# A change to a kernel

A Trainium2 kernel in Tile for eight cores. Each change is traced through the code before it is run; then its result is given, and at the end why.

## The inputs

From the reference program:

~~~python
kernel_name = 'mk_macaron_d1_jaxref_r8_64c3c9'
_drawn_inputs = setup_float32
def setup_float32(seed: int=0):
    np.random.seed(seed)
    _w = jnp.asarray
    def _L0_attn_setup():
        import jax, jax.numpy as jnp
        import numpy as np
        import math
        DIM = 128
        HEADS = 16
        DIM_K = DIM // HEADS
        SEQ = 256
        def _rope_tables(seq_len, dim):
            pos = jnp.arange(seq_len, dtype=jnp.float32)[:, None]
            freqs = jnp.exp(jnp.arange(0, dim, 2, dtype=jnp.float32) * (-math.log(10000.0) / dim))
            ang = pos * freqs
            return (jnp.cos(ang), jnp.sin(ang))
        def _apply_rope(x, cos, sin):
            even = x[..., ::2]
            odd = x[..., 1::2]
            return jnp.concatenate([even * cos - odd * sin, even * sin + odd * cos], axis=-1)
        key = jax.random.key(0)
        ks = jax.random.split(key, 6)
        B, S, D = (2, SEQ, DIM)
        scale = 1.0 / math.sqrt(D)
        return {'x': jax.random.normal(ks[0], (B, S, D), dtype=jnp.float32), 'wq': jax.random.normal(ks[1], (D, D), dtype=jnp.float32) * scale, 'wk': jax.random.normal(ks[2], (D, D), dtype=jnp.float32) * scale, 'wv': jax.random.normal(ks[3], (D, D), dtype=jnp.float32) * scale, 'wo_w': jax.random.normal(ks[4], (D, D), dtype=jnp.float32) * scale, 'wo_b': jax.random.normal(ks[5], (D,), dtype=jnp.float32) * 0.01}
    _L0_attn_in = _L0_attn_setup()
    def _L0_ffn_setup():
        import jax, jax.numpy as jnp
        import numpy as np
        E = 16
        K = 4
        B, S, H, I = (4, 128, 128, 256)
        key = jax.random.key(0)
        k0, k1, k2, k3 = jax.random.split(key, 4)
        scale = 0.02
        return {'hidden_states': jax.random.normal(k0, (B, S, H), jnp.float32), 'router_w': jax.random.normal(k1, (H, E), jnp.float32) * scale, 'router_b': jnp.zeros((E,), jnp.float32), 'w1': jax.random.normal(k2, (E, H, I), jnp.float32) * scale, 'b1': jnp.zeros((E, I), jnp.float32), 'w2': jax.random.normal(k3, (E, I, H), jnp.float32) * scale, 'b2': jnp.zeros((E, H), jnp.float32)}
    _L0_ffn_in = _L0_ffn_setup()
    _d = {'L0_attn_x': _L0_attn_in['x'], 'L0_attn_wq': _L0_attn_in['wq'], 'L0_attn_wk': _L0_attn_in['wk'], 'L0_attn_wv': _L0_attn_in['wv'], 'L0_attn_wo_w': _L0_attn_in['wo_w'], 'L0_attn_wo_b': _L0_attn_in['wo_b'], 'L0_ffn_router_w': _L0_ffn_in['router_w'], 'L0_ffn_router_b': _L0_ffn_in['router_b'], 'L0_ffn_w1': _L0_ffn_in['w1'], 'L0_ffn_b1': _L0_ffn_in['b1'], 'L0_ffn_w2': _L0_ffn_in['w2'], 'L0_ffn_b2': _L0_ffn_in['b2']}
    _x0 = _d['L0_attn_x']
    _d['L0_attn_x'] = jax.random.normal(jax.random.fold_in(jax.random.key(0), 1), (1, 2048, 128), dtype=_x0.dtype)
    del _x0
    return _d
def setup_float32(seed=0):
    import zlib
    import numpy as np
    out = dict(_drawn_inputs(seed))
    spreads = {'L0_ffn_router_b': (0.0, 0.1), 'L0_ffn_b1': (0.0, 0.8), 'L0_ffn_b2': (0.0, 0.1)}
    factors = {'L0_attn_wo_b': 4.698, 'L0_ffn_w1': 2.998, 'L0_ffn_w2': 2.694}
    for name, (base, spread) in spreads.items():
        noise = np.random.default_rng([zlib.crc32(name.encode()), seed]).standard_normal(out[name].shape)
        drawn = base * np.exp(spread * noise) if base else spread * noise
        out[name] = jnp.asarray(drawn.astype(out[name].dtype))
    for name, factor in factors.items():
        out[name] = (out[name] * factor).astype(out[name].dtype)
    return out
def setup_inputs():
    return {k: jnp.asarray(v).astype(jnp.bfloat16) for k, v in setup_float32(0).items()}
~~~

## The kernel

This version passes the check below.

~~~python
import math
import ml_dtypes
import numpy as np
import concourse.bass as bass
from concourse import mybir
BF = mybir.dt.bfloat16
F32 = mybir.dt.float32
U32 = mybir.dt.uint32
ALU = mybir.AluOpType
ACTF = mybir.ActivationFunctionType
AX = mybir.AxisListType
E, I, H = 16, 256, 128
NH, DK = 16, 8
KC = 128 + NH * 9
GROUPS = [list(range(8))]
NP_BF = ml_dtypes.bfloat16
def input_shard_spec():
    return {"L0_attn_x": (None, ("core_a", "core_b", "hbm"), None)}
def _rope_table():
    pos = np.arange(2048, dtype=np.float32)[:, None]
    freqs = np.exp(np.arange(0, 128, 2, dtype=np.float32) * (-math.log(10000.0) / 128)).astype(np.float32)
    ang = (pos * freqs).astype(np.float32)
    cos, sin = np.cos(ang), np.sin(ang)
    out = np.zeros((8, 128, 2, 256), np.float32)
    for r in range(8):
        for t in range(2):
            rows = r * 256 + 2 * np.arange(128) + t
            for half in range(2):
                out[r, half * 64:(half + 1) * 64, 0, t * 128:(t + 1) * 128] = cos[rows].T
                out[r, half * 64:(half + 1) * 64, 1, t * 128:(t + 1) * 128] = sin[rows].T
    return out.reshape(8, 128, 512)
def _consts():
    ident = np.eye(128, dtype=np.float32)
    mask = np.zeros((128, 4), np.float32)
    mask[np.arange(128), (np.arange(128) // 8) % 4] = 1.0
    iota = np.tile(np.arange(16, dtype=np.uint32), (128, 4)).view(np.float32)
    return np.concatenate([ident, mask, iota], axis=1)
def kernel(tc, ins, outs):
    nc = tc.nc
    x_in = ins["L0_attn_x"]
    rope_dram = nc.inline_tensor(_rope_table(), name="rope_tab")
    const_dram = nc.inline_tensor(_consts(), name="const_tab")
    ind_dram = nc.inline_tensor(np.repeat(np.eye(16), 128, axis=1).astype(NP_BF), name="ind_tab")
    from contextlib import ExitStack
    with ExitStack() as ctx:
        P = ctx.enter_context(tc.sbuf_pool(name="persist", bufs=1))
        W = ctx.enter_context(tc.sbuf_pool(name="work", bufs=2))
        HB = ctx.enter_context(tc.sbuf_pool(name="hid", bufs=6))
        SM = ctx.enter_context(tc.sbuf_pool(name="small", bufs=4))
        PB = ctx.enter_context(tc.sbuf_pool(name="probs", bufs=4))
        PS = ctx.enter_context(tc.psum_pool(name="ps", bufs=3))
        PA = ctx.enter_context(tc.psum_pool(name="pa", bufs=1))
        x_bf = P.tile([128, 2, H], BF, name="x_bf")
        cst = P.tile([128, 196], F32, name="cst")
        ident = cst[:, 0:128]
        maskj = cst[:, 128:132]
        iota4 = cst[:, 132:196].bitcast(U32).rearrange("p (j e) -> p j e", j=4)
        b1p = P.tile([128, I], BF, name="b1p")
        ind = P.tile([128, 16 * 128], BF, name="ind")
        warm = P.tile([128, 512], BF, name="warm")
        econ = P.tile([128, 3], F32, name="econ")
        nhalf = P.tile([128, 1], F32, name="nhalf")
        w1 = [P.tile([128, 4, I], BF, name=f"w1_{j}") for j in range(4)]
        w2 = [P.tile([128, 4, I], BF, name=f"w2_{j}") for j in range(4)]
        rw = P.tile([128, E], BF, name="rw")
        rb = P.tile([128, E], BF, name="rb")
        b2r = P.tile([16, H], BF, name="b2r")
        wraw = P.tile([128, 4, 128], BF, name="wraw")
        wob = P.tile([128, H], BF, name="wob")
        rope = P.tile([128, 2, 256], F32, name="rope")
        nc.vector.memset(warm[:], 0.0)
        nc.vector.memset(b1p[:], 0.0)
        nc.vector.memset(ind[:], 0.0)
        nc.gpsimd.memset(nhalf[:], -0.5)
        nc.gpsimd.memset(econ[:], math.e)
        def load_w1(j, eng):
            eng.dma_start(out=w1[j][:], in_=ins["L0_ffn_w1"][4 * j:4 * j + 4, :, :].rearrange("e h i -> h e i"))
        def load_w2(j, eng):
            eng.dma_start(out=w2[j][:], in_=ins["L0_ffn_w2"][4 * j:4 * j + 4, :, :].rearrange("e (p c) h -> p e (c h)", c=2))
        def row(ap, n):
            return ap.rearrange("(o e) -> o e", o=1).broadcast_to([128, n])
        pid = nc.partition_id()
        nc.sync.dma_start(out=x_bf[:], in_=x_in[0, :, :].rearrange("(p t) h -> p t h", t=2))
        nc.scalar.dma_start(out=cst[:], in_=const_dram[:, :])
        load_w1(0, nc.sync)
        nc.scalar.dma_start(out=b1p[0:16, :], in_=ins["L0_ffn_b1"][:, :])
        nc.sync.dma_start(out=rw[:], in_=ins["L0_ffn_router_w"][:, :])
        nc.scalar.dma_start(out=ind[0:16, :], in_=ind_dram[:, :])
        nc.sync.dma_start(out=rb[:], in_=row(ins["L0_ffn_router_b"][:], E))
        nc.scalar.preload_act_table(ACTF.Gelu)
        load_w1(1, nc.sync)
        load_w2(0, nc.sync)
        nc.sync.dma_start(out=b2r[:], in_=ins["L0_ffn_b2"][:, :])
        load_w1(2, nc.sync)
        load_w2(1, nc.sync)
        load_w1(3, nc.sync)
        load_w2(2, nc.sync)
        load_w2(3, nc.sync)
        nc.scalar.dma_start(out=wraw[:, 0, :], in_=ins["L0_attn_wq"][:, :])
        nc.scalar.dma_start(out=wraw[:, 1, :], in_=ins["L0_attn_wk"][:, :])
        nc.sync.dma_start(out=wraw[:, 2, :], in_=ins["L0_attn_wv"][:, :])
        nc.sync.dma_start(out=wraw[:, 3, :], in_=ins["L0_attn_wo_w"][:, :])
        nc.sync.dma_start(out=rope[:].rearrange("p a b -> p (a b)"), in_=rope_dram[bass.ds(pid, 1), :, :].rearrange("o p f -> (o p) f"))
        nc.sync.dma_start(out=wob[:], in_=row(ins["L0_attn_wo_b"][:], H))
        pool_slot = [nc.gpsimd.compute_val((nc.gpsimd.partition_id() + (i + 1)) % 8) if False else (nc.gpsimd.partition_id() + (i + 1)) % 8 for i in range(7)]
        wps = PS.tile([128, 512], F32, tag="sc", name="wps")
        for _ in range(7):
            nc.tensor.matmul(wps[:], lhsT=warm[:, 0:128], rhs=warm[:], start=True, stop=True)
        identb = P.tile([128, 128], BF, name="identb")
        def ln_stats(src):
            st = SM.tile([128, 6], F32, tag="st", name="st")
            nc.vector.bn_stats(out=st[:], in_=src)
            mv = SM.tile([128, 2], F32, tag="mv", name="mv")
            nc.vector.bn_aggr(out=mv[:], in_=st[:])
            rs = SM.tile([128, 1], F32, tag="rs", name="rs")
            ve = SM.tile([128, 1], F32, tag="ve", name="ve")
            nc.vector.tensor_scalar_add(ve[:], mv[:, 1:2], 1e-5)
            nc.gpsimd.tensor_tensor(out=rs[:], in0=ve[:], in1=nhalf[:], op=ALU.pow)
            return mv, rs
        def ln_apply(src, dst, mv, rs):
            nc.vector.tensor_scalar(out=dst, in0=src, scalar1=mv[:, 0:1], scalar2=rs[:], op0=ALU.subtract, op1=ALU.mult)
        rwf = P.tile([128, E], F32, name="rwf")
        class Moe:
            def __init__(self, t, xs, nm):
                self.t, self.xs, self.nm = t, xs, f"{nm}{t}"
                self.early = nm == "a"
                self.hT = {}
                self.hp = {}
                self.xT = P.tile([128, H], BF, name=f"xT{self.nm}")
            def pre(self):
                mv, rs = ln_stats(self.xs)
                yield
                xn = W.tile([128, H], F32, tag="xn", name="xn")
                ln_apply(self.xs, xn[:], mv, rs)
                ch = PA.tile([128, 512], F32, tag=f"pa{self.t}", name="ch")
                pt, pl, pc, pb = ch[:, 0:128], ch[:, 128:144], ch[0:16, 144:272], ch[:, 272:400]
                nc.tensor.transpose(out=pt, in_=xn[:], identity=ident)
                nc.vector.tensor_copy(out=self.xT[:], in_=pt)
                xTf = W.tile([128, H], F32, tag="xTf", name="xTf")
                if self.early:
                    nc.scalar.copy(out=xTf[:], in_=pt)
                else:
                    nc.vector.tensor_copy(out=xTf[:], in_=pt)
                yield
                nc.tensor.matmul(pl, lhsT=xTf[:], rhs=rwf[:], start=True, stop=True)
                lg = SM.tile([128, E], F32, tag="lg", name="lg")
                nc.vector.tensor_tensor(out=lg[:], in0=pl, in1=rb[:], op=ALU.add)
                v8 = SM.tile([128, 8], F32, tag="v8", name="v8")
                nc.vector.max(out=v8[:], in_=lg[:])
                z = SM.tile([128, 3], F32, tag="z", name="z")
                nc.vector.tensor_tensor(out=z[:], in0=v8[:, 1:4], in1=v8[:, 0:1].broadcast_to([128, 3]), op=ALU.subtract)
                ez = P.tile([128, 4], F32, name=f"ez{self.nm}")
                nc.gpsimd.memset(ez[:, 0:1], 1.0)
                nc.gpsimd.tensor_tensor(out=ez[:, 1:4], in0=econ[:], in1=z[:], op=ALU.pow)
                i8 = SM.tile([128, 8], U32, tag="i8", name="i8")
                nc.vector.max_index(out=i8[:], in_max=v8[:], in_values=lg[:])
                eq = SM.tile([128, 4, E], F32, tag="eq", name="eq")
                nc.vector.tensor_tensor(out=eq[:], in0=iota4, in1=i8[:, 0:4].unsqueeze(2).broadcast_to([128, 4, E]), op=ALU.is_equal)
                ssum = SM.tile([128, 1], F32, tag="ssum", name="ssum")
                nc.vector.tensor_reduce(out=ssum[:], in_=ez[:], axis=AX.X, op=ALU.add)
                eqw = SM.tile([128, 4, E], F32, tag="eqw", name="eqw")
                nc.vector.tensor_tensor(out=eqw[:], in0=eq[:], in1=ez[:].unsqueeze(2).broadcast_to([128, 4, E]), op=ALU.mult)
                ri = SM.tile([128, 1], F32, tag="ri", name="ri")
                nc.vector.reciprocal(out=ri[:], in_=ssum[:])
                em = SM.tile([128, E], F32, tag="em", name="em")
                nc.vector.tensor_reduce(out=em[:], in_=eqw[:].rearrange("p j e -> p e j"), axis=AX.X, op=ALU.add)
                self.cw = P.tile([128, E], F32, name=f"cw{self.nm}")
                nc.vector.tensor_scalar(out=self.cw[:], in0=em[:], scalar1=ri[:], scalar2=0.5, op0=ALU.mult, op1=ALU.mult)
                yield
                nc.tensor.transpose(out=pc, in_=self.cw[:], identity=ident)
                cT = SM.tile([16, 128], BF, tag="cT", name="cT")
                nc.vector.tensor_copy(out=cT[:], in_=pc)
                yield
                nc.tensor.matmul(pb, lhsT=cT[:], rhs=b2r[:], start=True, stop=True)
                self.acc = [P.tile([128, H], F32, name=f"acc{self.nm}_{k}") for k in range(2)]
                nc.vector.tensor_tensor(out=self.acc[0][:], in0=pb, in1=self.xs, op=ALU.add)
                self.po = PA.tile([128, 2, 2, H], F32, tag=f"pa{self.t}", name="po")
                yield
            def bias(self, u):
                hp = PS.tile([128, 2, 4, 128], F32, tag="sc", name="hp")
                for c in range(2):
                    nc.tensor.matmul(hp[:, c, :, :], lhsT=b1p[:].rearrange("e (p c) -> e c p", c=2)[:, c, :],
                                     rhs=ind[:, u * 512:(u + 1) * 512], start=True, stop=True, skip_group_check=True)
                self.hp[u] = hp
            def l1(self, u):
                if u not in self.hp:
                    self.bias(u)
                hp = self.hp.pop(u)
                for c in range(2):
                    for ee in range(4):
                        wt = w1[u][:, ee, :].rearrange("h (p c) -> h c p", c=2)
                        nc.tensor.matmul(hp[:, c, ee, :], lhsT=wt[:, c, :], rhs=self.xT[:], start=False, stop=True,
                                         skip_group_check=True)
                hT = HB.tile([128, 2, 4, 128], BF, tag="hT", name="hT")
                nc.scalar.activation(out=hT[:].rearrange("p c e n -> p (c e n)"), in_=hp[:].rearrange("p c e n -> p (c e n)"), func=ACTF.Gelu)
                self.hT[u] = hT
            def l2(self, u):
                hT = self.hT.pop(u)
                for k in range(2):
                    po = self.po[:, k, :, :]
                    for e2 in range(2):
                        ee = 2 * k + e2
                        for c in range(2):
                            nc.tensor.matmul(po[:, e2, :], lhsT=hT[:, c, ee, :], rhs=w2[u][:, ee, c * 128:(c + 1) * 128],
                                             start=(c == 0), stop=(c == 1))
                    for e2 in range(2):
                        e = 4 * u + 2 * k + e2
                        if e == 1:
                            nc.vector.tensor_scalar(out=self.acc[1][:], in0=po[:, e2, :], scalar1=self.cw[:, e:e + 1], scalar2=None, op0=ALU.mult)
                        else:
                            nc.vector.scalar_tensor_tensor(out=self.acc[e2][:], in0=po[:, e2, :], scalar=self.cw[:, e:e + 1], in1=self.acc[e2][:],
                                                           op0=ALU.mult, op1=ALU.add)
            def final(self, dst):
                nc.vector.tensor_tensor(out=dst, in0=self.acc[0][:], in1=self.acc[1][:], op=ALU.add)
        def step(g, n=1):
            for _ in range(n):
                next(g, None)
        wT = P.tile([128, 6, 128], BF, name="wT")
        def prep_weights():
            pw = PS.tile([128, 4, 128], BF, tag="sc", name="pw")
            for i in range(4):
                nc.tensor.transpose(out=pw[:, i, :], in_=wraw[:, i, :], identity=identb[:])
            yield
            for i in range(2):
                pt = pw[:, i, :].rearrange("p (e two) -> p two e", two=2)
                for half in range(2):
                    nc.scalar.copy(out=wT[:, 2 * i, 64 * half:64 * half + 64], in_=pt[:, half, :])
                nc.scalar.mul(wT[:, 2 * i + 1, 0:64], pt[:, 1, :], -1.0)
                nc.scalar.copy(out=wT[:, 2 * i + 1, 64:128], in_=pt[:, 0, :])
            nc.scalar.copy(out=wT[:, 4:6, :], in_=pw[:, 2:4, :])
        x1 = [P.tile([128, H], F32, name=f"x1_{t}") for t in range(2)]
        kv_own = [P.tile([128, KC], BF, name=f"kv_own{t}") for t in range(2)]
        kv_rem = [P.tile([128, 8, KC], BF, name=f"kv_rem{t}") for t in range(2)]
        kv_ord = [P.tile([128, 7, KC], BF, name=f"kv_ord{t}") for t in range(2)]
        qm = P.tile([128, 2, 4, 128], BF, name="qm")
        for t in range(2):
            nc.gpsimd.memset(kv_own[t][:, 128:KC], 1.0)
        def heads(ap, d):
            return ap.rearrange("p (h d) -> p h d", h=NH)
        def qkv(t, cc):
            mv, rs = ln_stats(x1[t][:])
            xn = W.tile([128, H], BF, tag="xnb", name="xnb")
            ln_apply(x1[t][:], xn[:], mv, rs)
            ps = PS.tile([128, 2, 512], F32, tag="sc", name="qkvps")
            pt = ps[:, 0, 0:64].bitcast(BF)
            pk = ps[:, 0, 128:384].rearrange("p (a n) -> p a n", a=2)
            pv_ = ps[:, 0, 384:512]
            pq = ps[:, 1, 0:256].rearrange("p (a n) -> p a n", a=2)
            nc.tensor.transpose(out=pt, in_=xn[:], identity=identb[:])
            xT2 = W.tile([128, H], BF, tag="xT2", name="xT2")
            nc.vector.tensor_copy(out=xT2[:], in_=pt)
            yield
            for ab in range(2):
                nc.tensor.matmul(pk[:, ab, :], lhsT=wT[:, 2 + ab, :], rhs=xT2[:], start=True, stop=True)
            nc.tensor.matmul(pv_, lhsT=xT2[:], rhs=wT[:, 4, :], start=True, stop=True)
            for ab in range(2):
                nc.tensor.matmul(pq[:, ab, :], lhsT=wT[:, ab, :], rhs=xT2[:], start=True, stop=True)
            nc.scalar.copy(out=heads(kv_own[t][:, 128:KC], 9)[:, :, 0:8], in_=heads(pv_, 8))
            t1 = W.tile([128, 2, 128], F32, tag="t1", name="t1")
            nc.vector.tensor_tensor(out=t1[:], in0=pk, in1=rope[:, :, t * 128:(t + 1) * 128], op=ALU.mult)
            nc.vector.tensor_tensor(out=kv_own[t][:, 0:128], in0=t1[:, 0, :], in1=t1[:, 1, :], op=ALU.add)
            recv = cc.sems[t]
            inc = cc.remote_dma_broadcast_einops(kv_rem[t][:], kv_own[t][:], remote_sem=recv, repeat="R p f -> S p R f")
            cc.wait_inc(recv, inc, acquire=[kv_rem[t][:]])
            t2 = W.tile([128, 2, 128], F32, tag="t2", name="t2")
            nc.vector.tensor_tensor(out=t2[:], in0=pq, in1=rope[:, :, t * 128:(t + 1) * 128], op=ALU.mult)
            qT = W.tile([128, 128], BF, tag="qT", name="qT")
            nc.vector.tensor_tensor(out=qT[:], in0=t2[:, 0, :], in1=t2[:, 1, :], op=ALU.add)
            for j in range(4):
                nc.vector.tensor_scalar(out=qm[:, t, j, :], in0=qT[:], scalar1=maskj[:, j:j + 1], scalar2=None, op0=ALU.mult)
            yield
        def reorder(t):
            for i in range(7):
                nc.gpsimd.tensor_copy(out=kv_ord[t][:, i, :], in_=kv_rem[t][:, bass.ds(pool_slot[i], 1), :].rearrange("p o f -> p (o f)"))
        scale = 1.0 / math.sqrt(DK)
        att = [P.tile([128, H], BF, name=f"att{t}") for t in range(2)]
        x2 = [P.tile([128, H], F32, name=f"x2_{t}") for t in range(2)]
        xw = [P.tile([128, H], F32, name=f"xw_{t}") for t in range(2)]
        class Attn:
            lag = []
            def __init__(self, qt):
                self.qt = qt
                self.pv = PA.tile([128, NH, 9], F32, tag=f"pa{qt}", name="pv")
                self.n = 0
            def half(self, src):
                half, kT, vv = self.n % 2, src[:, 0:128], heads(src[:, 128:KC], 9)
                first, last = self.n == 0, self.n == 31
                self.n += 1
                sc = PS.tile([128, 2, 4, 128], F32, tag="sc", name="sc")
                for gg in range(2):
                    g = 2 * half + gg
                    nc.tensor.matmul(sc[:, gg, :, :], lhsT=kT[32 * g:32 * g + 32, :], rhs=qm[32 * g:32 * g + 32, self.qt, :, :], start=True, stop=True)
                pr = PB.tile([128, 8, 128], BF, tag="pr", name="pr")
                nc.scalar.activation(out=pr[:], in_=sc[:].rearrange("p a b c -> p (a b) c"), func=ACTF.Exp, scale=scale)
                def pv():
                    for hh in range(8):
                        h = 8 * half + hh
                        nc.tensor.matmul(self.pv[:, h, :], lhsT=pr[:, hh, :], rhs=vv[:, h, :], start=(first and hh == 0), stop=(last and hh == 7), skip_group_check=True)
                Attn.lag.append(pv)
                while len(Attn.lag) > 2:
                    Attn.lag.pop(0)()
            @staticmethod
            def drain():
                while Attn.lag:
                    Attn.lag.pop(0)()
        def post(qt, at):
            pv = at.pv
            rc = SM.tile([128, NH], F32, tag="rc", name="rc")
            nc.vector.reciprocal(out=rc[:], in_=pv[:, :, 8])
            nc.vector.tensor_tensor(out=heads(att[qt][:], 8), in0=pv[:, :, 0:8], in1=rc[:].unsqueeze(2).broadcast_to([128, NH, DK]), op=ALU.mult)
            yield
            ps = PA.tile([128, 512], F32, tag=f"pa{qt}", name="wops")
            pt, po = ps[:, 0:64].bitcast(BF), ps[:, 64:192]
            nc.tensor.transpose(out=pt, in_=att[qt][:], identity=identb[:])
            aT = W.tile([128, H], BF, tag="aT", name="aT")
            nc.vector.tensor_copy(out=aT[:], in_=pt)
            yield
            nc.tensor.matmul(po, lhsT=aT[:], rhs=wT[:, 5, :], start=True, stop=True)
            nc.vector.tensor_tensor(out=x2[qt][:], in0=po, in1=xw[qt][:], op=ALU.add)
            yield
        ET = mybir.EngineType
        ctx.enter_context(tc.manual_schedule(engines={ET.PE, ET.Activation, ET.Pool, ET.SP}))
        mA, mB = (Moe(t, x_bf[:, t, :], "a") for t in range(2))
        gA, gB = mA.pre(), mB.pre()
        mA.bias(0)
        mA.bias(1)
        step(gA)
        step(gB)
        step(gA)
        step(gB)
        nc.vector.tensor_copy(out=rwf[:], in_=rw[:])
        mA.l1(0)
        step(gA)
        mA.l1(1)
        step(gB)
        nc.vector.tensor_copy(out=identb[:], in_=ident)
        mA.l1(2)
        mA.l1(3)
        mB.l1(0)
        step(gA)
        mB.bias(1)
        step(gA)
        mA.l2(0)
        mB.l1(1)
        step(gB)
        mA.l2(1)
        step(gB)
        mB.l1(2)
        pw = prep_weights()
        mA.l2(2)
        mB.l1(3)
        mA.l2(3)
        step(pw)
        mA.final(x1[0][:])
        step(pw)
        with tc.collective(replica_groups=GROUPS, shared_outs=[kv_rem[0][:], kv_rem[1][:]], sems=2) as cc:
            qA, qB = (qkv(t, cc) for t in range(2))
            mB.l2(0)
            mB.l2(1)
            step(qA)
            mB.l2(2)
            step(qA)
            mB.l2(3)
            mB.final(x1[1][:])
            a0 = Attn(0)
            a0.half(kv_own[0])
            a0.half(kv_own[0])
            step(qB)
            reorder(0)
            step(qB)
            reorder(1)
        for t in range(2):
            nc.vector.tensor_tensor(out=xw[t][:], in0=x1[t][:], in1=wob[:], op=ALU.add)
        for i in range(7):
            a0.half(kv_ord[0][:, i, :])
            a0.half(kv_ord[0][:, i, :])
        a0.half(kv_own[1])
        a0.half(kv_own[1])
        for i in range(7):
            a0.half(kv_ord[1][:, i, :])
            a0.half(kv_ord[1][:, i, :])
        a1 = Attn(1)
        mA, mB = (Moe(t, x2[t][:], "b") for t in range(2))
        def rest(m, t, at):
            yield from post(t, at)
            yield from m.pre()
        rA, rB = rest(mA, 0, a0), rest(mB, 1, a1)
        srcs = [kv_own[0][:], kv_own[1][:]] + [kv_ord[t][:, i, :] for t in range(2) for i in range(7)]
        for i, src in enumerate(srcs):
            a1.half(src)
            a1.half(src)
            if i >= 1:
                step(rA)
        for _ in rA:
            pass
        mA.bias(0)
        Attn.drain()
        mA.l1(0)
        y = [P.tile([128, H], BF, name=f"y{t}") for t in range(2)]
        yall = P.tile([128, 8, 2, H], BF, name="yall")
        with tc.collective(replica_groups=GROUPS, shared_outs=[yall[:]], sems=2) as cc:
            def send(t):
                inc = cc.remote_dma_broadcast_einops(yall[:, :, t, :], y[t][:], remote_sem=cc.sems[t], repeat="R p f -> S p R f")
                cc.wait_inc(cc.sems[t], inc, acquire=[yall[:, :, t, :]])
            step(rB)
            mA.l1(1)
            step(rB)
            mA.l2(0)
            step(rB)
            mA.l1(2)
            step(rB)
            mA.l2(1)
            mA.l1(3)
            step(rB)
            mA.l2(2)
            mB.bias(0)
            mB.l1(0)
            step(rB)
            mA.l2(3)
            mB.l1(1)
            mB.l1(2)
            step(rB)
            mA.final(y[0][:])
            send(0)
            step(rB)
            mB.l2(0)
            mB.l1(3)
            mB.l2(1)
            mB.l2(2)
            mB.l2(3)
            mB.final(y[1][:])
            send(1)
        nc.sync.dma_start(out=outs[0][0, :, :].rearrange("(r p t) h -> p r (t h)", r=8, t=2), in_=yall[:].rearrange("p r t h -> p r (t h)"))
~~~

## The check

Each version is built for the chip and then run in the instruction-level simulator with its race detector on. The run must end, and the outputs must be finite and agree with the reference within bounds. A version can fail by a data race, a semaphore race, a deadlock, NaN or inf, wrong values, a read of memory that it has not written, or a refusal by the build. The simulator fills memory that was never written with NaN and refuses most reads of bytes that still belong to an earlier tile. Tile gives a tile its slot at its first write; tiles of one tag take their slots in the order in which the code first writes them, while other ready work may be reordered; a deadlock over slots is found when the kernel is built.

## Change 1, to the kernel above

~~~diff
--- before.py
+++ after.py
@@ -1,5 +1,4 @@
 import math
-import ml_dtypes
 import numpy as np
 import concourse.bass as bass
 from concourse import mybir
@@ -13,7 +12,6 @@
 NH, DK = 16, 8
 KC = 128 + NH * 9
 GROUPS = [list(range(8))]
-NP_BF = ml_dtypes.bfloat16
 def input_shard_spec():
     return {"L0_attn_x": (None, ("core_a", "core_b", "hbm"), None)}
 def _rope_table():
@@ -40,7 +38,6 @@
     x_in = ins["L0_attn_x"]
     rope_dram = nc.inline_tensor(_rope_table(), name="rope_tab")
     const_dram = nc.inline_tensor(_consts(), name="const_tab")
-    ind_dram = nc.inline_tensor(np.repeat(np.eye(16), 128, axis=1).astype(NP_BF), name="ind_tab")
     from contextlib import ExitStack
     with ExitStack() as ctx:
         P = ctx.enter_context(tc.sbuf_pool(name="persist", bufs=1))
@@ -56,7 +53,7 @@
         maskj = cst[:, 128:132]
         iota4 = cst[:, 132:196].bitcast(U32).rearrange("p (j e) -> p j e", j=4)
         b1p = P.tile([128, I], BF, name="b1p")
-        ind = P.tile([128, 16 * 128], BF, name="ind")
+        ind = [P.tile([128, 4, 128], BF, name=f"ind{u}") for u in range(4)]
         warm = P.tile([128, 512], BF, name="warm")
         econ = P.tile([128, 3], F32, name="econ")
         nhalf = P.tile([128, 1], F32, name="nhalf")
@@ -70,7 +67,6 @@
         rope = P.tile([128, 2, 256], F32, name="rope")
         nc.vector.memset(warm[:], 0.0)
         nc.vector.memset(b1p[:], 0.0)
-        nc.vector.memset(ind[:], 0.0)
         nc.gpsimd.memset(nhalf[:], -0.5)
         nc.gpsimd.memset(econ[:], math.e)
         def load_w1(j, eng):
@@ -85,7 +81,6 @@
         load_w1(0, nc.sync)
         nc.scalar.dma_start(out=b1p[0:16, :], in_=ins["L0_ffn_b1"][:, :])
         nc.sync.dma_start(out=rw[:], in_=ins["L0_ffn_router_w"][:, :])
-        nc.scalar.dma_start(out=ind[0:16, :], in_=ind_dram[:, :])
         nc.sync.dma_start(out=rb[:], in_=row(ins["L0_ffn_router_b"][:], E))
         nc.scalar.preload_act_table(ACTF.Gelu)
         load_w1(1, nc.sync)
@@ -96,13 +91,15 @@
         load_w1(3, nc.sync)
         load_w2(2, nc.sync)
         load_w2(3, nc.sync)
-        nc.scalar.dma_start(out=wraw[:, 0, :], in_=ins["L0_attn_wq"][:, :])
-        nc.scalar.dma_start(out=wraw[:, 1, :], in_=ins["L0_attn_wk"][:, :])
+        for u in range(4):
+            nc.scalar.copy(out=ind[u][:], in_=ident[:, 4 * u:4 * u + 4].unsqueeze(2).broadcast_to([128, 4, 128]))
+        nc.sync.dma_start(out=wraw[:, 0, :], in_=ins["L0_attn_wq"][:, :])
+        nc.sync.dma_start(out=wraw[:, 1, :], in_=ins["L0_attn_wk"][:, :])
         nc.sync.dma_start(out=wraw[:, 2, :], in_=ins["L0_attn_wv"][:, :])
         nc.sync.dma_start(out=wraw[:, 3, :], in_=ins["L0_attn_wo_w"][:, :])
         nc.sync.dma_start(out=rope[:].rearrange("p a b -> p (a b)"), in_=rope_dram[bass.ds(pid, 1), :, :].rearrange("o p f -> (o p) f"))
         nc.sync.dma_start(out=wob[:], in_=row(ins["L0_attn_wo_b"][:], H))
-        pool_slot = [nc.gpsimd.compute_val((nc.gpsimd.partition_id() + (i + 1)) % 8) if False else (nc.gpsimd.partition_id() + (i + 1)) % 8 for i in range(7)]
+        pool_slot = [(nc.gpsimd.partition_id() + (i + 1)) % 8 for i in range(7)]
         wps = PS.tile([128, 512], F32, tag="sc", name="wps")
         for _ in range(7):
             nc.tensor.matmul(wps[:], lhsT=warm[:, 0:128], rhs=warm[:], start=True, stop=True)
@@ -127,12 +124,12 @@
                 self.hT = {}
                 self.hp = {}
                 self.xT = P.tile([128, H], BF, name=f"xT{self.nm}")
-            def pre(self):
+            def pre(self, ps):
                 mv, rs = ln_stats(self.xs)
                 yield
                 xn = W.tile([128, H], F32, tag="xn", name="xn")
                 ln_apply(self.xs, xn[:], mv, rs)
-                ch = PA.tile([128, 512], F32, tag=f"pa{self.t}", name="ch")
+                ch = ps or PA.tile([128, 512], F32, tag=f"pa{self.t}", name="ch")
                 pt, pl, pc, pb = ch[:, 0:128], ch[:, 128:144], ch[0:16, 144:272], ch[:, 272:400]
                 nc.tensor.transpose(out=pt, in_=xn[:], identity=ident)
                 nc.vector.tensor_copy(out=self.xT[:], in_=pt)
@@ -174,13 +171,12 @@
                 nc.tensor.matmul(pb, lhsT=cT[:], rhs=b2r[:], start=True, stop=True)
                 self.acc = [P.tile([128, H], F32, name=f"acc{self.nm}_{k}") for k in range(2)]
                 nc.vector.tensor_tensor(out=self.acc[0][:], in0=pb, in1=self.xs, op=ALU.add)
-                self.po = PA.tile([128, 2, 2, H], F32, tag=f"pa{self.t}", name="po")
                 yield
             def bias(self, u):
                 hp = PS.tile([128, 2, 4, 128], F32, tag="sc", name="hp")
                 for c in range(2):
                     nc.tensor.matmul(hp[:, c, :, :], lhsT=b1p[:].rearrange("e (p c) -> e c p", c=2)[:, c, :],
-                                     rhs=ind[:, u * 512:(u + 1) * 512], start=True, stop=True, skip_group_check=True)
+                                     rhs=ind[u][:], start=True, stop=True, skip_group_check=True)
                 self.hp[u] = hp
             def l1(self, u):
                 if u not in self.hp:
@@ -196,20 +192,19 @@
                 self.hT[u] = hT
             def l2(self, u):
                 hT = self.hT.pop(u)
-                for k in range(2):
-                    po = self.po[:, k, :, :]
-                    for e2 in range(2):
-                        ee = 2 * k + e2
-                        for c in range(2):
-                            nc.tensor.matmul(po[:, e2, :], lhsT=hT[:, c, ee, :], rhs=w2[u][:, ee, c * 128:(c + 1) * 128],
-                                             start=(c == 0), stop=(c == 1))
-                    for e2 in range(2):
-                        e = 4 * u + 2 * k + e2
-                        if e == 1:
-                            nc.vector.tensor_scalar(out=self.acc[1][:], in0=po[:, e2, :], scalar1=self.cw[:, e:e + 1], scalar2=None, op0=ALU.mult)
-                        else:
-                            nc.vector.scalar_tensor_tensor(out=self.acc[e2][:], in0=po[:, e2, :], scalar=self.cw[:, e:e + 1], in1=self.acc[e2][:],
-                                                           op0=ALU.mult, op1=ALU.add)
+                po = PA.tile([128, 4, H], F32, tag=f"pa{u % 2}", name="po")
+                for ee in range(4):
+                    for c in range(2):
+                        nc.tensor.matmul(po[:, ee, :], lhsT=hT[:, c, ee, :], rhs=w2[u][:, ee, c * 128:(c + 1) * 128],
+                                         start=(c == 0), stop=(c == 1))
+                for ee in range(4):
+                    e = 4 * u + ee
+                    acc = self.acc[ee % 2]
+                    if e == 1:
+                        nc.vector.tensor_scalar(out=acc[:], in0=po[:, ee, :], scalar1=self.cw[:, e:e + 1], scalar2=None, op0=ALU.mult)
+                    else:
+                        nc.vector.scalar_tensor_tensor(out=acc[:], in0=po[:, ee, :], scalar=self.cw[:, e:e + 1], in1=acc[:],
+                                                       op0=ALU.mult, op1=ALU.add)
             def final(self, dst):
                 nc.vector.tensor_tensor(out=dst, in0=self.acc[0][:], in1=self.acc[1][:], op=ALU.add)
         def step(g, n=1):
@@ -231,8 +226,8 @@
         x1 = [P.tile([128, H], F32, name=f"x1_{t}") for t in range(2)]
         kv_own = [P.tile([128, KC], BF, name=f"kv_own{t}") for t in range(2)]
         kv_rem = [P.tile([128, 8, KC], BF, name=f"kv_rem{t}") for t in range(2)]
-        kv_ord = [P.tile([128, 7, KC], BF, name=f"kv_ord{t}") for t in range(2)]
-        qm = P.tile([128, 2, 4, 128], BF, name="qm")
+        kv_ord = [[P.tile([128, KC], BF, name=f"kv_ord{t}_{i}") for i in range(7)] for t in range(2)]
+        qm = [P.tile([128, 4, 128], BF, name=f"qm{t}") for t in range(2)]
         for t in range(2):
             nc.gpsimd.memset(kv_own[t][:, 128:KC], 1.0)
         def heads(ap, d):
@@ -267,11 +262,11 @@
             qT = W.tile([128, 128], BF, tag="qT", name="qT")
             nc.vector.tensor_tensor(out=qT[:], in0=t2[:, 0, :], in1=t2[:, 1, :], op=ALU.add)
             for j in range(4):
-                nc.vector.tensor_scalar(out=qm[:, t, j, :], in0=qT[:], scalar1=maskj[:, j:j + 1], scalar2=None, op0=ALU.mult)
+                nc.vector.tensor_scalar(out=qm[t][:, j, :], in0=qT[:], scalar1=maskj[:, j:j + 1], scalar2=None, op0=ALU.mult)
             yield
         def reorder(t):
             for i in range(7):
-                nc.gpsimd.tensor_copy(out=kv_ord[t][:, i, :], in_=kv_rem[t][:, bass.ds(pool_slot[i], 1), :].rearrange("p o f -> p (o f)"))
+                nc.gpsimd.tensor_copy(out=kv_ord[t][i][:], in_=kv_rem[t][:, bass.ds(pool_slot[i], 1), :].rearrange("p o f -> p (o f)"))
         scale = 1.0 / math.sqrt(DK)
         att = [P.tile([128, H], BF, name=f"att{t}") for t in range(2)]
         x2 = [P.tile([128, H], F32, name=f"x2_{t}") for t in range(2)]
@@ -289,7 +284,7 @@
                 sc = PS.tile([128, 2, 4, 128], F32, tag="sc", name="sc")
                 for gg in range(2):
                     g = 2 * half + gg
-                    nc.tensor.matmul(sc[:, gg, :, :], lhsT=kT[32 * g:32 * g + 32, :], rhs=qm[32 * g:32 * g + 32, self.qt, :, :], start=True, stop=True)
+                    nc.tensor.matmul(sc[:, gg, :, :], lhsT=kT[32 * g:32 * g + 32, :], rhs=qm[self.qt][32 * g:32 * g + 32, :, :], start=True, stop=True)
                 pr = PB.tile([128, 8, 128], BF, tag="pr", name="pr")
                 nc.scalar.activation(out=pr[:], in_=sc[:].rearrange("p a b c -> p (a b) c"), func=ACTF.Exp, scale=scale)
                 def pv():
@@ -303,14 +298,14 @@
             def drain():
                 while Attn.lag:
                     Attn.lag.pop(0)()
-        def post(qt, at):
+        def post(qt, at, ps):
             pv = at.pv
             rc = SM.tile([128, NH], F32, tag="rc", name="rc")
             nc.vector.reciprocal(out=rc[:], in_=pv[:, :, 8])
             nc.vector.tensor_tensor(out=heads(att[qt][:], 8), in0=pv[:, :, 0:8], in1=rc[:].unsqueeze(2).broadcast_to([128, NH, DK]), op=ALU.mult)
             yield
-            ps = PA.tile([128, 512], F32, tag=f"pa{qt}", name="wops")
-            pt, po = ps[:, 0:64].bitcast(BF), ps[:, 64:192]
+            ps = ps or PA.tile([128, 512], F32, tag=f"pa{qt}", name="wops")
+            pt, po = ps[:, 400:464].bitcast(BF), ps[:, 272:400]
             nc.tensor.transpose(out=pt, in_=att[qt][:], identity=identb[:])
             aT = W.tile([128, H], BF, tag="aT", name="aT")
             nc.vector.tensor_copy(out=aT[:], in_=pt)
@@ -321,7 +316,7 @@
         ET = mybir.EngineType
         ctx.enter_context(tc.manual_schedule(engines={ET.PE, ET.Activation, ET.Pool, ET.SP}))
         mA, mB = (Moe(t, x_bf[:, t, :], "a") for t in range(2))
-        gA, gB = mA.pre(), mB.pre()
+        gA, gB = mA.pre(None), mB.pre(None)
         mA.bias(0)
         mA.bias(1)
         step(gA)
@@ -372,20 +367,21 @@
         for t in range(2):
             nc.vector.tensor_tensor(out=xw[t][:], in0=x1[t][:], in1=wob[:], op=ALU.add)
         for i in range(7):
-            a0.half(kv_ord[0][:, i, :])
-            a0.half(kv_ord[0][:, i, :])
+            a0.half(kv_ord[0][i])
+            a0.half(kv_ord[0][i])
         a0.half(kv_own[1])
         a0.half(kv_own[1])
         for i in range(7):
-            a0.half(kv_ord[1][:, i, :])
-            a0.half(kv_ord[1][:, i, :])
+            a0.half(kv_ord[1][i])
+            a0.half(kv_ord[1][i])
         a1 = Attn(1)
         mA, mB = (Moe(t, x2[t][:], "b") for t in range(2))
         def rest(m, t, at):
-            yield from post(t, at)
-            yield from m.pre()
+            ps = PS.tile([128, 512], F32, tag="sc", name="chain") if t else None
+            yield from post(t, at, ps)
+            yield from m.pre(ps)
         rA, rB = rest(mA, 0, a0), rest(mB, 1, a1)
-        srcs = [kv_own[0][:], kv_own[1][:]] + [kv_ord[t][:, i, :] for t in range(2) for i in range(7)]
+        srcs = [kv_own[0][:], kv_own[1][:]] + [kv_ord[t][i][:] for t in range(2) for i in range(7)]
         for i, src in enumerate(srcs):
             a1.half(src)
             a1.half(src)
@@ -397,11 +393,11 @@
         Attn.drain()
         mA.l1(0)
         y = [P.tile([128, H], BF, name=f"y{t}") for t in range(2)]
-        yall = P.tile([128, 8, 2, H], BF, name="yall")
-        with tc.collective(replica_groups=GROUPS, shared_outs=[yall[:]], sems=2) as cc:
+        yall = [P.tile([128, 8, H], BF, name=f"yall{t}") for t in range(2)]
+        with tc.collective(replica_groups=GROUPS, shared_outs=[yall[0][:], yall[1][:]], sems=2) as cc:
             def send(t):
-                inc = cc.remote_dma_broadcast_einops(yall[:, :, t, :], y[t][:], remote_sem=cc.sems[t], repeat="R p f -> S p R f")
-                cc.wait_inc(cc.sems[t], inc, acquire=[yall[:, :, t, :]])
+                inc = cc.remote_dma_broadcast_einops(yall[t][:], y[t][:], remote_sem=cc.sems[t], repeat="R p f -> S p R f")
+                cc.wait_inc(cc.sems[t], inc, acquire=[yall[t][:]])
             step(rB)
             mA.l1(1)
             step(rB)
@@ -430,4 +426,5 @@
             mB.l2(3)
             mB.final(y[1][:])
             send(1)
-        nc.sync.dma_start(out=outs[0][0, :, :].rearrange("(r p t) h -> p r (t h)", r=8, t=2), in_=yall[:].rearrange("p r t h -> p r (t h)"))
+        for t in range(2):
+            nc.sync.dma_start(out=outs[0][0, :, :].rearrange("(r p t) h -> t p r h", r=8, t=2)[t], in_=yall[t][:])
~~~

### Trace

**Step 1. The hunks in order.**
- The `ml_dtypes` import, `NP_BF` and the inline table `ind_dram` go.
- `ind` becomes four tiles `ind{u}` of [128, 4, 128] BF; its memset and its DMA go.
- Four `nc.scalar.copy` fill `ind[u]` from `ident`; the two `wraw` loads move from the scalar to the sync queue; `pool_slot` loses its dead branch.
- `pre` takes `ps`, and `ch = ps or PA.tile(... tag=f"pa{self.t}")`. The `self.po` allocation at the end of `pre` goes.
- `bias` reads `ind[u][:]`.
- `l2` allocates `po` on every call under `tag=f"pa{u % 2}"`, [128, 4, H] F32.
- `kv_ord` and `qm` become lists of tiles, with matching index changes.
- `post` takes `ps`; `pt` moves to columns 400:464 and `po` to 272:400.
- `gA, gB = mA.pre(None), mB.pre(None)`; `rest` gives t=1 a tile of tag `sc`.
- `yall` becomes two tiles, with one output DMA per t.

**Step 2. The new `ind` tiles.** Does every row that the bias matmul contracts have a written value? The matmul reads all 128 partitions of `b1p` and `ind[u]`. The copy writes all 128 partitions: `ident[:, 4*u:4*u+4].unsqueeze(2).broadcast_to([128, 4, 128])`. For u=0, row 1 is 1 in block 1 and 0 elsewhere; for u=3, row 15 is 1 in block 3. Rows 16 to 127 are 0 in columns 0 to 15 of the identity. The values equal the old `np.repeat(np.eye(16), 128, axis=1)` blocks. `cst` is loaded by the scalar-queue DMA that precedes the copies, and Tile places the wait. A ScalarE copy from F32 to BF in SBUF is legal, and 0 and 1 are exact. This place is sound.

**Step 3. `qm`, `kv_ord`, `yall`.** `qm[t][:, j, :]` for j=0..3 fills [128, 4, 128]; the read `qm[self.qt][32 * g:32 * g + 32, :, :]` streams 512 columns, as before. `kv_ord[t][i]` is written whole by `reorder` and read as `src[:, 0:128]` and `src[:, 128:KC]`, the way `kv_own[0]` already is. For `yall[t]`, [128, 8, H] meets the view `"(r p t) h -> t p r h"` at index t, shape [128, 8, 128]. Shapes agree, and each acquire covers a whole tile.

**Step 4. PSUM space.** Tag `sc` has 3 slots of 2×4×128×4 = 4096 bytes, 6 banks. `pa0` and `pa1` have one slot each of 4×128×4 = 2048 bytes, 1 bank each. The total stays at 8 banks, with no growth.

**Step 5. The tags of `l2` in the first phase.** The old `po` of Moe A lived in `pa0` and that of Moe B in `pa1`, each allocated at the end of its own `pre`. The new tag follows u, so Moe A's `l2(1)` takes `pa1`, the slot of Moe B's `ch`. Is that `ch` finished by then?

The yields of `pre` divide it so: call 1 does `ln_stats`; call 2 transposes into `pt` and copies; call 3 does the `pl` matmul and the router arithmetic; call 4 transposes `cw` into `pc` and copies `cT`; call 5 runs `nc.tensor.matmul(pb, lhsT=cT[:], rhs=b2r[:], ...)` and adds `pb` into `acc[0]`.

The calls in the main sequence, which the diff does not alter:
- gA 1, gB 1, gA 2, gB 2. The `ch` of A is first written in `pa0`, the `ch` of B in `pa1`.
- `mA.l1(0)`, gA 3, `mA.l1(1)`, gB 3.
- `mA.l1(2)`, `mA.l1(3)`, `mB.l1(0)`, gA 4, `mB.bias(1)`, gA 5.
- `mA.l2(0)`: u=0, tag `pa0`. The `ch` of A had its last access in gA 5, so the slot can pass.
- `mB.l1(1)`, gB 4.
- `mA.l2(1)`: u=1, tag `pa1`. The `ch` of B is still to be written and read by gB 5.
- gB 5: matmul into `pb = ch[:, 272:400]` of the same tile.

**Step 6. Can the order be rescued by rescheduling?** The first write of `po` in `mA.l2(1)` is a TensorE matmul. It needs the only slot of `pa1`, which is freed when all accessors of B's `ch` are done. One of these is the `pb` matmul, also on TensorE and written after `mA.l2(1)`. The line `tc.manual_schedule(engines={ET.PE, ET.Activation, ET.Pool, ET.SP})` names PE, so TensorE's instructions stay in code order on the plain reading of that line. Hence the matmul of `po` stands in front of the `pb` matmul and waits for it. VectorE is not in the set, but its freedom cannot help: the blocked pair is on PE alone. With `bufs=1` there is no second slot. This is a cycle: `po` waits for the release of `ch`, the release waits for `pb`, and `pb` waits behind `po`.

**Step 7. The other `l2` calls of the first phase.** `mA.l2(2)` takes `pa0` and `mA.l2(3)` takes `pa1` after gB 5. `mB.l2(0..3)` alternate later; `a0.pv` takes `pa0` after the last of them. These would be in order if step 6 did not stop first.

**Step 8. The second phase.** Here the chain of t=1 has its own `sc` slot. Does it close? `a1.pv` sits in `pa1` and is last read in rB call 1, before `mA.l2(1)`. `chain` holds one of the three `sc` slots from rB call 2 to call 8, leaving two for `hp`. B's `xT` is written at call 5, before `mB.l1(0)`; its `acc[0]` is written at call 8, after `send(0)` and before `mB.l2(0)`. In `post`, columns 272:400 and 400:464 do not overlap. The second phase is in order. The chain tile that removes the conflict there has no counterpart in the first phase, where `gB` gets `None`.

**Step 9. Weighing.** The one fault is the `pa1` slot between B's `ch` and the `po` of `mA.l2(1)`. It does not depend on timing, because both matmuls are on the manually ordered PE and the tag has one slot. A stale read would need the slot to be handed over early, which the release on all accessors prevents. The forecast is a slot deadlock found while the kernel is built.

Verdict before the run: it deadlocks (chance of passing: 4 in 100).

### Result

The version deadlocked.

~~~text
concourse.bass_interp.DeadlockException: Deadlock detected!
Tile po_415 (needed by I-416, InstMatmult from kernel.py::198) is waiting for a slot of tag 'pa1' of pool 'pa' (bufs=1); all of that tag's slots are held by ch_265.
If the tiles on a line above must be live at the same time, raise bufs= for their tag or give some of them another tag.
Core 0, ins I-417, InstMatmult from kernel.py::198 deadlocked waiting for instruction I-416, InstMatmult from kernel.py::198 to start in instruction I-417
Core 0, ins I-418, InstMatmult from kernel.py::198 deadlocked waiting for instruction I-417, InstMatmult from kernel.py::198 to start in instruction I-418
Core 0, ins I-422, InstMatmult from kernel.py::198 deadlocked waiting for instruction I-417, InstMatmult from kernels/tile_own_c
~~~

## Trying a fix

Steps 5 and 6 found it: `po_415` is the `po` of `mA.l2(1)`, `ch_265` is B's `ch` holding `pa1`, and I-416 is the first matmul waiting. The message is cut afterwards. A repair must put gB call 5 before `mA.l2(1)`, keeping the alternating tags.

~~~diff
--- before.py
+++ after.py
@@ -339,6 +339,6 @@
         mB.l1(1)
         step(gB)
+        step(gB)
         mA.l2(1)
-        step(gB)
         mB.l1(2)
         pw = prep_weights()
~~~

B's `pb` matmul now precedes `mA.l2(1)` on TensorE and needs only `cT` and `b2r`, so `ch` can release `pa1`. The six `hT` slots still suffice: `mB.l1(2)` takes the slot freed by `mA.l2(0)`, and `mB.l1(3)` that of `mA.l2(1)`. Later `pa` tiles follow finished ones. The hidden risk is in checks not yet reached, such as the simulator with its race detector. That risk looks small. Chance of passing: 88 in 100.

The patched version passed the check.

The pass confirms that the one swap removes the cycle and uncovers no second fault for the check; the patched version was not run on a chip. The patch cures the fault and keeps the alternating tags. It gives up the `mA.l2(1)` matmuls that TensorE had between gB calls 4 and 5. The words "must put gB call 5 before" are too strong: B's `ch` in another tag, as with `chain`, also removes this conflict, though no run shown tried it.

## Why change 1 failed

The deciding rule is the slot rule: a tag with one slot passes to its next tile only when every access to the earlier tile is done, and an access queued behind the new tile's first write on the same ordered engine never gets done. The rule is Tile's, and the message bears it out. Before the change Moe A's `po` stayed in `pa0`, and B's was allocated after the `pb` add in B's own `pre`.

On a chip. The build stops while the instructions are being ordered, so no program exists and nothing reaches a chip.

The trace in hindsight. Step 6 decided it, using the call list of step 5. Recounted: `pre` has five yields, `sc` takes 3 × 2 = 6 banks and the `pa` tags two more, and rB has 3 + 5 = 8 calls. Step 6 took PE's code order from "the plain reading" of `tc.manual_schedule`, whose body is not printed; the deadlock, and the pass of the patched version with gB's fifth step written before `mA.l2(1)`, bear it out. That pass also supports what steps 2, 3, 7 and 8 closed, since the patched version keeps those lines, though no run tested them alone. The trace named no second fault.

To carry over. When a change gives a tile a tag chosen by a different index, list every tile of that one-slot tag in call order across interleaved generators. Where a manually ordered engine makes the new tile's first write, check that this engine's accesses to the old tile are all written before it, and that no other access to the old tile waits for work queued behind it.
